# A change to a kernel

A Trainium2 kernel in raw Bass. Each change is traced through the code before it is run; then its result is given, and at the end why.

## The inputs

From the reference program:

~~~python
kernel_name = 'mk_vit_tower_d1_tok_img1024_r4_d50052'
~~~

The reference program's inputs, by name, type and shape:

~~~text
x: float32 [16, 256, 256, 1]
L0_tok_Wa: float32 [1024, 1]
L0_tok_ba: float32 [1]
L0_tok_Wd1: float32 [3072, 3]
L0_tok_bd1: float32 [3]
L0_tok_Wd2: float32 [12288, 3]
L0_tok_bd2: float32 [3]
L0_tok_Wd3: float32 [49152, 3]
L0_tok_bd3: float32 [3]
L0_attn_Wq: float32 [256, 256]
L0_attn_bq: float32 [256]
L0_attn_Wk: float32 [256, 256]
L0_attn_bk: float32 [256]
L0_attn_Wv: float32 [256, 256]
L0_attn_bv: float32 [256]
L0_ffn_w1: float32 [1024, 256]
L0_ffn_b1: float32 [1024]
L0_ffn_w2: float32 [256, 1024]
L0_ffn_b2: float32 [256]
~~~

## The kernel

This version passes the check below. Parts that the changes do not touch are left out, as marked.

~~~python
from contextlib import ExitStack
import numpy as np
import concourse.bass as bass
from concourse import mybir
ALU = mybir.AluOpType
ACT = mybir.ActivationFunctionType
AX_X = mybir.AxisListType.X
F32 = mybir.dt.float32
BF16 = mybir.dt.bfloat16
FP16 = mybir.dt.float16
FP8 = mybir.dt.float8e4
I32 = mybir.dt.int32
P = 128
IMAGES = 16
PAIRS = IMAGES // 2
TOK = 256
E = 256
HEADS = 16
HD = E // HEADS
W = 64
HID = 4 * E
EPS = 1e-5
BIG = 3.0e38
PARTS = ((0, 0), (0, 1), (0, 2), (1, 0), (1, 1), (2, 0))
KROWS = HD * len(PARTS)
VW = HD + 1
XC = 8 * 128
D1, D2, D3, DA = 0, 768, 960, 1008
OFF = dict(load_h=-6, ln1_stats=-4, ln1_rstd=-3, ln1_norm=-2, n1_hi=-2, n1_lo=-1, tr1=0, qt=1, q_rest=3, q_mid=4,
           q_low=5, put_q=6, kt=3, k_rest=5, k_mid=6, k_low=7, put_k=8, get0=8, get1=12, sa=12, v=12, v_again=13, max0=16, mt0=18,
           max1=20, mt1=22, load_res=22, sb=20, pv=21, ae0=25, ae1=29, res=30, ln2_stats=31, ln2_rstd=32, ln2_norm=33,
           n2_hi=34, n2_lo=35, tr2=36, up0=37, up1=38, up2=39, up3=40, down=42, out_add=45, store=46)
TOFF = dict(x_load=-28, wave_cols=-23, wave_rows=-22, wave_2=-21, wave_3=-20, dot0=-21, dot1=-21, dot2=-18, dots_2=-18,
            dots_3=-17, sums=-17, logits=-16, expo=-15, gates=-15, scale_deep=-14, scale_1=-13, merge_3=-13, merge_2=-12,
            merge_lo=-11, merge_hi=-10, merge_even=-9, merge_odd=-8, h_store=-7)
FIRST_SLOT = min(TOFF.values())
FIRST_ROUND, LAST_ROUND = 3, 6
LAST_SLOT = 8 * (IMAGES - 1) + max(OFF.values())
W_GROUPS = (dict(max=-7, scale=-6, split=-5, matrices=(0, 3)), dict(max=9, scale=10, split=11, matrices=(3, 4)))
ONES_ROW = 11
GENERAL = ((0, 0, "up3", 0), (0, 1, "tr1", 1), (1, 1, "qt", 0), (2, 0, "down", 1), (3, 0, "kt", 0), (4, 0, "tr2", 1),
           (4, 1, "v", 0), (5, 0, "up0", 1), (6, 0, "up1", 0), (7, 0, "up2", 1))
BANK = {name: bank for _, _, name, bank in GENERAL}
HI_LO = ((0, 0), (0, 1), (1, 0))
N_SCALE = 2.0 ** 11
W_TOP = 2.0 ** 14
W_LEAST = 2.0 ** -100
class Image:
    def __init__(self, r, c):
        self.r, self.c = r, c
        self.par = c % 2
        self.static = isinstance(r, int)
    def count(self, per, add=0):
        k = per * self.c + add
        return k if self.static else self.r * (2 * per) + k
    def half(self, per, add=0):
        k = per * (self.c // 2) + add
        return k if self.static else self.r * per + k
    def past(self, n):
        return not self.static or self.c >= n
    def back(self, n):
        return Image(self.r, self.c - n)
class Slot:
    def __init__(self, r, s):
        self.r, self.s = r, s
        self.static = isinstance(r, int)
    def image(self, off):
        c, rest = divmod(self.s - off, 8)
        if rest or (self.static and not 0 <= c < IMAGES):
            return None
        return Image(self.r, c)
    def stage(self, name):
        return self.image(OFF[name])
    def heads(self, name):
        for j in range(8):
            i = self.image(OFF[name] + j)
            if i is not None:
                yield i, j
    def pair(self, name):
        k, rest = divmod(self.s - TOFF[name], 16)
        if rest or (self.static and not 0 <= k < PAIRS):
            return None
        return Pair(self.r, k)
class Pair:
    def __init__(self, r, k):
        self.r, self.k = r, k
        self.static = isinstance(r, int)
    def count(self, per, add=0):
        k = per * self.k + add
        return k if self.static else self.r * per + k
    def index(self):
        return self.k if self.static else self.r + self.k
    def past(self, n):
        return not self.static or self.k >= n
def run_slots(engine, body):
    for s in range(FIRST_SLOT, 16 * FIRST_ROUND):
        body(Slot(0, s))
    with engine.Fori(FIRST_ROUND, LAST_ROUND) as r:
        for s in range(16):
            body(Slot(r, s))
    for s in range(16 * LAST_ROUND, LAST_SLOT + 1):
        body(Slot(0, s))
def build(nc, x, wqkv, w1, w2, wtok, small, rows, consts, out):
    h_dram = nc.dram_tensor("h_dram", [IMAGES, TOK, E], F32, kind="Internal").ap()
    qk_dram = nc.dram_tensor("qk_dram", [2, 2, 3, E, TOK], BF16, kind="Internal").ap()
    with ExitStack() as ctx:
        def sb(name, shape, dt=F32):
            return ctx.enter_context(nc.sbuf_tensor(name, shape, dt))
        def ps(name, shape):
            return ctx.enter_context(nc.psum_tensor(name, shape, F32))
        def sem(name):
            return ctx.enter_context(nc.semaphore(name))
        wqkv_sb = sb("wqkv_sb", [P, 3, 2, E])
        w1_sb = sb("w1_sb", [P, 2, HID])
        wqkv_16 = sb("wqkv_16", [P, 2, 3, 2, E], FP16)
        w1_16 = sb("w1_16", [P, 2, 2, HID], FP16)
        w_abs = sb("w_abs", [P, 2, 4])
        w_top = sb("w_top", [4, 4])
        w_diag = sb("w_diag", [4, 2, 4])
        w_scales = sb("w_scales", [P, 2, 4])
        ones4 = sb("ones4", [4, P])
        w_scale = w_scales[:].rearrange("p a m -> p (a m)")
        w2_raw = sb("w2_raw", [P, HID // P, E])
        w2_q = sb("w2_q", [P, HID // P, E], FP8)
        wtok_sb = sb("wtok_sb", [P, 3 * DA + 16])
        small_sb = sb("small_sb", [P, 16])
        rows_sb = sb("rows_sb", [P, 2 * E + 10])
        consts_sb = sb("consts_sb", [P, 2 * P + 20])
        b2_q = sb("b2_q", [P, E], FP16)
        ident_bf = sb("ident_bf", [P, P], BF16)
        ident_16 = sb("ident_16", [P, P], FP16)
        minus_half = sb("minus_half", [P, 2])
        n_scale = sb("n_scale", [P, 2])
        eps = sb("eps", [P, 2])
        ident = consts_sb[:, 0:P]
        same_image = consts_sb[:, P:2 * P]
        logit_scale = consts_sb[:, 2 * P:2 * P + 10]
# ... lines 138 to 140 left out
        bv, b2, logit_bias = rows_sb[:, 0:E], rows_sb[:, E:2 * E], rows_sb[:, 2 * E:2 * E + 10]
# ... lines 142 to 156 left out
        def bands(at, rows_):
            n = rows_ * 16 * rows_
            return [det[:, at + b * n:at + (b + 1) * n].rearrange("p (a b) -> p a b", a=rows_) for b in range(3)]
# ... lines 160 to 170 left out
        stack = [sb(f"stack_{t}", [KROWS + 1, 2, HEADS, TOK], BF16) for t in "qk"]
# ... lines 172 to 188 left out
        n2_16 = sb("n2_16", [P, 2, 2, E], FP16)
        n2t = sb("n2t", [P, 2, 2, TOK], FP16)
        hid_q = sb("hid_q", [P, HID // P, TOK], FP8)
        mlp_q = sb("mlp_q", [P, 2, E], FP16)
        final = sb("final", [P, 2, E])
        ps_a = ps("ps_a", [P, 2, 512])
        ps_b = ps("ps_b", [P, 2, 512])
        ps_o = ps("ps_o", [P, 2, 512])
        ps_g = ps("ps_g", [P, 2, 512])
        row_ps = [ps_o[:, g, 384:512].bitcast(BF16)[0:8, :] for g in range(2)]
        sums_ps = ps_g[:, BANK["up3"], 0:10]
        w_in = sem("w_in")
        tok_w_in = sem("tok_w_in")
        const_in = sem("const_in")
        x_in = sem("x_in")
        h_stored = sem("h_stored")
        h1_in = [sem(f"h1_in{k}") for k in range(2)]
        res_in = [sem(f"res_in{k}") for k in range(2)]
        qk_put = [sem(f"qk_put{k}") for k in range(2)]
        qk_got = [[sem(f"qk_got{g}{k}") for k in range(2)] for g in range(2)]
        row_in = [[sem(f"row_in{g}{k}") for k in range(2)] for g in range(2)]
        stored = sem("stored")
        S = {n: sem(n) for n in (
            "vals_set", "ones_set", "w_ready", "w_abs_in", "w_abs_done", "w_diag_in", "w_scale_done", "w_scale_in", "w_hi", "w_lo",
            "cols_split", "waved", "waved_deep", "dotted", "sums_done", "logits_in", "logits_ok", "expo_done", "scaled", "scaled_deep", "merged",
            "stats1", "rstd1_ready", "n1_ready", "tr1_done", "n1t_ready", "qt_done", "kt_done",
            "q_full", "k_full", "q_high", "k_high", "n1_hi", "n1_lo", "n2_hi", "n2_lo", "scale1", "scale2", "q_rest", "k_rest", "q_mid", "k_mid", "q_low", "k_low",
            "v_done", "vals_in", "vals_ready", "sa_done", "max_done", "neg_max_ready", "mt_done", "row_ready", "ghost_ready",
            "sb_done", "exp_done", "pv_done", "att_half", "h2_ready", "stats2_ready", "rstd2_ready", "n2_ready",
            "tr2_done", "n2t_ready", "up_done", "relu_done", "down_done", "mlp_ready", "final_ready", "pool_step", "eps1", "eps2")}
        emptied = {"tr1": ("n1t_ready", 1, 0), "qt": ("q_full", 1, 0), "kt": ("k_full", 1, 0), "v": ("vals_in", 1, 0),
                   "tr2": ("n2t_ready", 1, 0),
                   "up0": ("relu_done", 4, 0), "up1": ("relu_done", 4, 1), "up2": ("relu_done", 4, 2),
                   "up3": ("relu_done", 4, 3), "down": ("mlp_ready", 1, 0)}
        def wait_bank(pe, slot, stage):
            bank = BANK[stage]
            order = [(s, n) for s, _, n, b in GENERAL if b == bank]
            at = [n for _, n in order].index(stage)
            for back in range(1, 60):
                turn, k = divmod(at - back, len(order))
                s8, name = order[k]
                when = slot.s - slot.s % 8 + 8 * turn + s8
                if slot.static and not 0 <= (when - OFF[name]) // 8 < IMAGES:
                    continue
                sem_name, per, add = emptied[name]
                pe.wait_ge(S[sem_name], Slot(slot.r, when).stage(name).count(per, add + 1))
                return
        def wait_all(engine, *waits):
            ready = [(semaphore, value if isinstance(value, int) else engine.to_reg(value)) for semaphore, value in waits]
            for semaphore, value in ready:
                engine.wait_ge(semaphore, value)
        def wavelet(engine, TT, slot, mine):
            def split_rows(lo, hi, dets, apx):
                TT(apx, lo[:, 0::2, :], lo[:, 1::2, :], ALU.add)
                TT(dets[0], lo[:, 0::2, :], lo[:, 1::2, :], ALU.subtract)
                TT(dets[1], hi[:, 0::2, :], hi[:, 1::2, :], ALU.add)
                return TT(dets[2], hi[:, 0::2, :], hi[:, 1::2, :], ALU.subtract)
            def split_cols(src, lo, hi):
                TT(lo, src[:, :, 0::2], src[:, :, 1::2], ALU.add)
                return TT(hi, src[:, :, 0::2], src[:, :, 1::2], ALU.subtract)
            def merge_rows(a, b, dst):
                TT(dst[:, 0::2, :], a, b, ALU.add)
                TT(dst[:, 1::2, :], a, b, ALU.subtract)
            def merge_cols(lo, hi, dst, op, odd):
                TT(dst[:, :, odd::2], lo, hi, op)
# ... lines 254 to 295 left out
            if (p := slot.pair("merge_even")) is not None and mine(p):
                if p.past(1):
                    engine.wait_ge(h_stored, p.count(64))
                merge_cols(low[:], high[:], merged, ALU.add, 0)
            if (p := slot.pair("merge_odd")) is not None and mine(p):
                merge_cols(low[:], high[:], merged, ALU.subtract, 1)
                engine.drain().then_inc(S["merged"], 1)
        with nc.Block() as block:
            @block.sync
            def _(sp):
                def load_tokens(dst, image, semaphore):
                    src = h_dram[image.c if image.static else image.r * 2 + image.c]
                    sp.dma_start(dst, src.rearrange("(b p) e -> p b e", p=P)).then_inc(semaphore, 16)
                def weights():
                    sp.dma_start(wtok_sb[:], wtok).then_inc(tok_w_in, 16)
                    sp.dma_start(consts_sb[:], consts).then_inc(const_in, 16)
                    sp.dma_start(small_sb[:], small).then_inc(w_in, 16)
                    sp.dma_start(rows_sb[:], rows).then_inc(const_in, 16)
                    sp.dma_start(wqkv_sb[:], wqkv).then_inc(w_in, 16)
                    sp.dma_start(w1_sb[:], w1).then_inc(w_in, 16)
                    sp.dma_start(w2_raw[:], w2).then_inc(w_in, 16)
                def body(slot):
                    for g in range(2):
                        if (i := slot.stage(f"mt{g}")) is not None:
                            sp.wait_ge(S["row_ready"], i.count(2, g + 1))
                            sp.dma_start(stack[0][KROWS:KROWS + 1, i.par, 8 * g:8 * g + 8, :],
                                         neg_max_row[:, g, :]).then_inc(row_in[g][i.par], 16)
                    if (p := slot.pair("h_store")) is not None:
                        sp.wait_ge(S["merged"], p.count(1, 1))
                        for i in range(2):
                            for s in range(2):
                                rows_of = h_dram[p.index() * 2 + i, :, s * P:(s + 1) * P]
                                at = i * W + s * 32
                                sp.dma_start(rows_of.rearrange("(b j) c -> b j c", j=8),
                                             merged[at:at + 32, :, :]).then_inc(h_stored, 16)
                    if (i := slot.stage("load_h")) is not None:
                        wait_all(sp, (h_stored, i.half(64, 64)), *([(S["n1_ready"], i.count(1, -1))] if i.past(2) else []))
                        load_tokens(h1[:, i.par], i, h1_in[i.par])
                    for t, name, ready in ((0, "put_q", "q_low"), (1, "put_k", "k_low")):
                        if (i := slot.stage(name)) is not None:
                            wait_all(sp, (S[ready], i.count(1, 1)),
                                     *([(qk_got[g][i.par], i.half(96)) for g in range(2)] if i.past(2) else []))
                            sp.dma_start(qk_dram[i.par, t].rearrange("s (e p) t -> p s e t", p=P),
                                         parts[t][:]).then_inc(qk_put[i.par], 16)
                    for g in range(2):
                        if (i := slot.stage(f"get{g}")) is not None:
                            wait_all(sp, (qk_put[i.par], i.half(32, 32)),
                                     *([(S["sb_done"], i.count(HEADS, -2 * HEADS + 8 * (g + 1)))] if i.past(2) else []))
                            n = 0
                            for a in range(3):
                                many = len([q for q, _ in PARTS if q == a])
                                for t in range(2):
                                    src = qk_dram[i.par, t, :, g * P:(g + 1) * P, :].rearrange("s (d h) t -> s d (h t)", d=HD)
                                    src = src[a:a + 1].to_broadcast([many, HD, 8 * TOK]) if t == 0 else src[0:many]
                                    dst = stack[t][n * HD:(n + many) * HD, i.par, 8 * g:8 * g + 8, :]
                                    dst = dst.rearrange("p h t -> p (h t)")
                                    sp.dma_start(dst, src).then_inc(qk_got[g][i.par], 16)
                                n += many
                    if (i := slot.stage("load_res")) is not None:
                        if i.past(2):
                            sp.wait_ge(S["h2_ready"], i.count(1, -1))
                        load_tokens(res[:, i.par], i, res_in[i.par])
                    if (i := slot.stage("store")) is not None:
                        sp.wait_ge(S["final_ready"], i.count(1, 1))
                        dst = out[i.c if i.static else i.r * 2 + i.c]
                        sp.dma_start(dst, final[:]).then_inc(stored, 16)
                    if (p := slot.pair("x_load")) is not None:
                        if p.past(1):
                            sp.wait_ge(S["cols_split"], p.count(1))
                        sp.dma_start(xb[:], x[p.index()].rearrange("p (a b) -> p a b", a=8)).then_inc(x_in, 16)
                        if p.static and p.k == 0:
                            weights()
                run_slots(sp, body)
                sp.wait_ge(h_stored, 64 * PAIRS)
                for k in range(2):
                    sp.wait_ge(qk_put[k], 32 * PAIRS)
                sp.wait_ge(stored, 16 * IMAGES)
            @block.gpsimd
            def _(pool):
                nc.gpsimd.memset(minus_half[:], -0.5)
                nc.gpsimd.memset(eps[:], EPS)
                nc.gpsimd.memset(n_scale[:], N_SCALE)
                pool.drain()
                def inverse_std(mv, ve, rs, chain, chain2, i, done):
                    nc.gpsimd.tensor_tensor(ve[:], mv[:, :, 1], eps[:], ALU.add).then_inc(chain, 1)
                    pool.wait_ge(chain, i.count(1, 1))
                    nc.gpsimd.tensor_tensor(ve[:], ve[:], minus_half[:], ALU.pow).then_inc(chain2, 1)
                    pool.wait_ge(chain2, i.count(1, 1))
                    nc.gpsimd.tensor_tensor(rs[:], ve[:], n_scale[:], ALU.mult).then_inc(done, 1)
                def body(slot):
                    if (i := slot.stage("ln1_rstd")) is not None:
                        pool.wait_ge(S["stats1"], i.count(1, 1))
                        if i.past(1):
                            pool.wait_ge(S["n1_ready"], i.count(1))
                        inverse_std(mean_var, var_eps, rstd, S["eps1"], S["scale1"], i, S["rstd1_ready"])
                    if (i := slot.stage("ln2_rstd")) is not None:
                        pool.wait_ge(S["stats2_ready"], i.count(1, 1))
                        if i.past(1):
                            pool.wait_ge(S["n2_ready"], i.count(1))
                        inverse_std(mean_var2, var_eps2, rstd2, S["eps2"], S["scale2"], i, S["rstd2_ready"])
                    for t, name in enumerate("qk"):
                        if (i := slot.stage(f"{name}_low")) is not None:
                            pool.wait_ge(S[f"{name}_mid"], i.count(1, 1))
                            nc.gpsimd.tensor_tensor(parts[t][:, 2], rest[t][:], parts[t][:, 1],
                                                    ALU.subtract).then_inc(S[f"{name}_low"], 1)
                    for n, src, dst in ((1, n1, n1_16), (2, n2, n2_16)):
                        if (i := slot.stage(f"n{n}_lo")) is not None:
                            pool.wait_ge(S[f"n{n}_hi"], i.count(1, 1))
                            nc.gpsimd.tensor_tensor(dst[:, 1], src[:], dst[:, 0], ALU.subtract).then_inc(S[f"n{n}_lo"], 1)
                    if (i := slot.stage("res")) is not None:
                        pool.wait_ge(S["att_half"], i.count(2, 2))
                        pool.wait_ge(res_in[i.par], i.half(16, 16))
                        if i.past(2):
                            pool.wait_ge(S["final_ready"], i.count(1, -1))
                        nc.gpsimd.tensor_tensor(h2[:, i.par], att[:], res[:, i.par], ALU.add).then_inc(S["h2_ready"], 1)
                    if (i := slot.stage("out_add")) is not None:
                        pool.wait_ge(S["mlp_ready"], i.count(1, 1))
                        if i.past(1):
                            pool.wait_ge(stored, i.count(16))
                        nc.gpsimd.tensor_tensor(final[:], mlp_q[:], h2[:, i.par], ALU.add).then_inc(S["final_ready"], 1)
                    wavelet(pool, nc.gpsimd.tensor_tensor, slot, lambda p: not (p.static and p.k == 0))
                run_slots(pool, body)
            @block.scalar
            def _(act):
                def body(slot):
                    for n, group in enumerate(W_GROUPS):
                        if slot.static and slot.s == group["split"]:
                            act.wait_ge(S["w_scale_in"], n + 1)
                            for m in range(*group["matrices"]):
                                whole, split = (wqkv_sb[:, m], wqkv_16[:, 0, m]) if m < 3 else (w1_sb[:], w1_16[:, 0])
                                last = nc.scalar.activation(split, whole, ACT.Copy, scale=w_scale[:, m:m + 1])
                            last.then_inc(S["w_hi"], 1)
                    def wait_up():
                        for n in range(4):
                            if (i := slot.stage(f"up{n}")) is not None:
                                act.wait_ge(S["up_done"], i.count(4, n + 1))
                                if n == 0 and i.past(1):
                                    act.wait_ge(S["down_done"], i.count(1))
# ... lines 434 to 436 left out
                    def row_out(g):
                        if (i := slot.stage(f"mt{g}")) is not None:
                            act.wait_ge(S["mt_done"], i.count(2, g + 1))
                            if i.past(1):
                                act.wait_ge(row_in[g][1 - i.par], i.back(1).half(16, 16))
                            nc.scalar.activation(neg_max_row[:, g, :], row_ps[g], ACT.Copy).then_inc(S["row_ready"], 1)
# ... lines 443 to 457 left out
                    def exponential(k):
                        for i, j in slot.heads("sb"):
                            h = 2 * j + k
                            act.wait_ge(S["sb_done"], i.count(HEADS, h + 1))
                            if i.past(1) or h >= 4:
                                act.wait_ge(S["pv_done"], i.count(HEADS, h - 3))
                            nc.scalar.activation(probs[:, h % 4, :], ps_b[:, h % 2, 0:320], ACT.Exp).then_inc(S["exp_done"], 1)
                    exponential(0)
                    row_out(0)
# ... lines 467 to 506 left out
                        if (i := slot.stage(f"n{n}_hi")) is not None:
                            act.wait_ge(S[f"n{n}_ready"], i.count(1, 1))
                            if i.past(1):
                                act.wait_ge(S[f"tr{n}_done"], i.count(1))
                            nc.scalar.activation(dst[:, 0], src[:], ACT.Copy).then_inc(S[f"n{n}_hi"], 1)
                run_slots(act, body)
            @block.vector
            def _(dve):
                V = nc.vector
                def ones_row():
                    V.memset(stack[1][KROWS:KROWS + 1, :, :, :].bitcast(F32), float(np.array([0x3F803F80], np.uint32).view(np.float32)[0]))
                    dve.drain().then_inc(S["ones_set"], 1)
                def weights_max(n, m0, m1):
                    if n == 0:
                        dve.wait_ge(w_in, 64)
                        V.memset(w_abs[:], 0.0)
                        V.memset(ones4[:], 1.0)
                        V.tensor_copy(ident_bf[:], ident)
                        V.tensor_copy(ident_16[:], ident)
                        dve.drain()
                    flat = wqkv_sb[:].rearrange("p m k e -> p m (k e)") if n == 0 else w1_sb[:].rearrange("p k e -> p (k e)")
                    V.tensor_reduce(w_abs[:, 0, m0:m1], flat, AX_X, ALU.max)
                    V.tensor_reduce(w_abs[:, 1, m0:m1], flat, AX_X, ALU.min)
                    dve.drain()
                    V.tensor_scalar(w_abs[:, 1, m0:m1], w_abs[:, 1, m0:m1], -1.0, None, ALU.mult)
                    dve.drain()
                    V.tensor_tensor(w_abs[:, 0, m0:m1], w_abs[:, 0, m0:m1], w_abs[:, 1, m0:m1], ALU.max)
                    dve.drain().then_inc(S["w_abs_in"], 1)
                def weights_scale(n, m0, m1):
                    dve.wait_ge(S["w_abs_done"], n + 1)
                    V.tensor_reduce(w_top[:, 0:1], ps_b[0:4, 0, 0:P], AX_X, ALU.max)
                    dve.drain()
                    V.tensor_scalar(w_top[:, 1:2], w_top[:, 0:1], W_LEAST, None, ALU.max)
                    dve.drain()
                    V.tensor_scalar(w_top[:, 2:3].bitcast(I32), w_top[:, 1:2].bitcast(I32), 0x7F800000, None, ALU.bitwise_and)
                    dve.drain()
                    V.reciprocal(w_top[:, 3:4], w_top[:, 2:3])
                    dve.drain()
                    V.tensor_scalar(w_diag[:, 0], ident[0:4, 0:4], w_top[:, 3:4], W_TOP, ALU.mult, ALU.mult)
                    V.tensor_scalar(w_diag[:, 1], ident[0:4, 0:4], w_top[:, 2:3], 1.0 / (W_TOP * N_SCALE), ALU.mult, ALU.mult)
                    dve.drain().then_inc(S["w_diag_in"], 1)
                    dve.wait_ge(S["w_scale_done"], n + 1)
                    V.tensor_copy(w_scales[:, :, m0:m1], ps_b[:, 0, 0:8].rearrange("p (a m) -> p a m", a=2)[:, :, m0:m1])
                    dve.drain()
                    if n == 0:
                        V.tensor_scalar(w_scale[:, 4:5], w_scale[:, 4:5], float(HD) ** -0.5, None, ALU.mult)
                        V.tensor_scalar(bq, bq, float(HD) ** -0.5, None, ALU.mult)
                        dve.drain()
                    dve.drain().then_inc(S["w_scale_in"], 1)
                def weights_lo(n, m0, m1):
                    dve.wait_ge(S["w_hi"], n + 1)
                    for m in range(m0, m1):
                        whole, hi, lo = ((wqkv_sb[:, m], wqkv_16[:, 0, m], wqkv_16[:, 1, m]) if m < 3 else
                                         (w1_sb[:], w1_16[:, 0], w1_16[:, 1]))
                        V.scalar_tensor_tensor(out=lo, in0=whole, scalar=w_scale[:, m:m + 1], in1=hi,
                                               op0=ALU.mult, op1=ALU.subtract)
                    if n == 1:
                        V.tensor_copy(w2_q[:], w2_raw[:], saturate=False)
                        V.tensor_copy(b2_q[:], b2)
                    dve.drain().then_inc(S["w_ready"], 1)
                V.memset(ps_a[:], -BIG)
                V.memset(vals[:], 0.0)
                dve.drain()
                for c in (VW - 1, 2 * VW - 1):
                    V.memset(vals[:, :, :, c:c + 1], 1.0)
                V.memset(vals[0:W, :, :, 3 * VW - 1:3 * VW], 1.0)
                V.memset(vals[W:P, :, :, 4 * VW - 1:4 * VW], 1.0)
                dve.drain().then_inc(S["vals_set"], 1)
                def body(slot):
                    if slot.static:
                        for n, group in enumerate(W_GROUPS):
                            for when, step in (("max", weights_max), ("scale", weights_scale), ("split", weights_lo)):
                                if slot.s == group[when]:
                                    step(n, *group["matrices"])
                        if slot.s == ONES_ROW:
                            ones_row()
                    wavelet(dve, V.tensor_tensor, slot, lambda p: p.static and p.k == 0)
                    def maximum(k):
                        for i, j in slot.heads("sa"):
                            h = 2 * j + k
                            dve.wait_ge(S["sa_done"], i.count(HEADS, h + 1))
                            V.tensor_reduce(maxes[:, i.par, :, h], ps_a[:, h % 2, 0:384].rearrange("p (b k) -> p b k", b=2),
                                            AX_X, ALU.max).then_inc(S["max_done"], 1)
                    maximum(0)
                    if (i := slot.stage("ln1_stats")) is not None:
# ... lines 592 to 661 left out
                    for g in range(2):
                        if (i := slot.stage(f"max{g}")) is not None:
                            hs = slice(8 * g, 8 * g + 8)
                            dve.wait_ge(S["max_done"], i.count(HEADS, 8 * g + 8))
                            if g == 0 and i.past(2):
                                dve.wait_ge(S["mt_done"], i.count(2, -2))
# ... lines 668 to 671 left out
                            V.tensor_scalar(ghost_in[:, i.par, :, hs], neg_max[:, i.par, :, hs], 0.0, None,
                                            ALU.min).then_inc(S["neg_max_ready"], 1)
                    for g in range(2):
                        if (i := slot.stage(f"ae{g}")) is not None:
                            dve.wait_ge(S["pv_done"], i.count(HEADS, 8 * g + 8))
                            dve.wait_ge(S["ghost_ready"], i.count(1, 1))
                            if g == 0 and i.past(1):
# ... lines 679 to 718 left out
                    if (i := slot.stage("v")) is not None:
                        dve.wait_ge(S["v_done"], i.count(1, 1))
                        if i.past(2):
                            dve.wait_ge(S["pv_done"], i.count(HEADS, -HEADS))
                        for b in range(2):
                            last = V.scalar_tensor_tensor(
# ... lines 725 to 728 left out
                    if (p := slot.pair("sums")) is not None:
                        dve.wait_ge(S["sums_done"], p.count(1, 1))
                        if p.static and p.k == 0:
                            dve.wait_ge(const_in, 32)
                        V.tensor_tensor(logit[:], sums_ps, logit_scale, ALU.mult).then_inc(S["logits_in"], 1)
                run_slots(dve, body)
            @block.tensor
            def _(pe):
                mm = nc.tensor.matmul
                def general(stage):
                    return ps_g[:, BANK[stage], :]
                def transposes(src, dst):
                    dst = dst.bitcast(FP16).rearrange("p (s e b t) -> p s e b t", s=2, e=2, b=2)
                    for part in range(2):
                        for e in range(2):
                            for b in range(2):
                                last = nc.tensor.transpose(dst[:, part, e, b, :], src[:, part, b, e * P:(e + 1) * P], ident_16[:])
                    return last
                def product(dst, weights, tokens):
                    for n, (a, b) in enumerate(HI_LO):
                        for k in range(2):
                            last = mm(dst, weights(a, k), tokens(b, k), start=(n + k == 0), stop=(n == len(HI_LO) - 1 and k == 1))
                    return last
                def scores_by_query(i, h):
                    q, k, dst = stack[0][0:KROWS, i.par, h, :], stack[1][0:KROWS, i.par, h, :], ps_a[:, h % 2, :]
                    mm(dst[:, 0:128], q[:, 0:128], k[:, 0:128], start=True, stop=True)
                    mm(dst[W:P, 128:192], q[:, 64:128], k[:, 128:192], start=True, stop=True)
                    mm(dst[:, 192:320], q[:, 128:256], k[:, 128:256], start=True, stop=True)
                    mm(dst[W:P, 320:384], q[:, 192:256], k[:, 64:128], start=True, stop=True).then_inc(S["sa_done"], 1)
                def scores_by_key(i, h):
                    q, k, dst = stack[0][:, i.par, h, :], stack[1][:, i.par, h, :], ps_b[:, h % 2, :]
                    mm(dst[:, 0:128], k[:, 0:128], q[:, 0:128], start=True, stop=True)
                    mm(dst[:, 128:256], k[:, 128:256], q[:, 128:256], start=True, stop=True)
                    mm(dst[0:W, 256:320], k[:, 128:192], q[:, 64:128], start=True, stop=True)
                    mm(dst[W:P, 256:320], k[:, 64:128], q[:, 192:256], start=True, stop=True).then_inc(S["sb_done"], 1)
                def attend(i, h):
                    pr, v = probs[:, h % 4, :], vals[:, i.par, h, :]
                    dst = ps_o[:, h // 8, (h % 8) * 2 * VW:(h % 8 + 1) * 2 * VW]
                    mm(dst[:, 0:VW], pr[:, 0:128], v[:, 0:VW], start=(h % 8 == 0), stop=False, skip_group_check=True)
                    mm(dst[:, VW:2 * VW], pr[:, 128:256], v[:, VW:2 * VW], start=False, stop=False, skip_group_check=True)
                    mm(dst[W:P, :], pr[:, 256:320], v[:, 2 * VW:4 * VW], start=False, stop=True,
                       skip_group_check=True).then_inc(S["pv_done"], 1)
                def body(slot):
                    for n, group in enumerate(W_GROUPS):
                        if slot.static and slot.s == group["max"]:
                            pe.wait_ge(S["w_abs_in"], n + 1)
                            nc.tensor.transpose(ps_b[0:4, 0, 0:P], w_abs[:, 0], ident).then_inc(S["w_abs_done"], 1)
                        if slot.static and slot.s == group["scale"]:
                            pe.wait_ge(S["w_diag_in"], n + 1)
                            mm(ps_b[:, 0, 0:8], ones4[:], w_diag[:].rearrange("q a m -> q (a m)"),
                               start=True, stop=True).then_inc(S["w_scale_done"], 1)
                    def heads(j8):
                        for i, j in slot.heads("sb"):
                            h = 2 * j + j8
                            if h % 8 == 0:
                                pe.wait_ge(row_in[h // 8][i.par], i.half(16, 16))
                            if i.past(1) or h >= 2:
                                pe.wait_ge(S["exp_done"], i.count(HEADS, h - 1))
                            if not i.past(2) and h == 0:
                                pe.wait_ge(S["ones_set"], 1)
                            scores_by_key(i, h)
                        for i, j in slot.heads("sa"):
                            h = 2 * j + j8
                            if h % 8 == 0:
                                pe.wait_ge(qk_got[h // 8][i.par], i.half(96, 96))
                            if i.past(1) or h >= 2:
                                pe.wait_ge(S["max_done"], i.count(HEADS, h - 1))
                            else:
                                pe.wait_ge(S["vals_set"], 1)
                            scores_by_query(i, h)
                        for i, j in slot.heads("pv"):
                            h = 2 * j + j8
                            if h == 0:
                                pe.wait_ge(S["vals_ready"], i.count(1, 1))
                            if h % 8 == 0:
                                pe.wait_ge(S["row_ready"], i.count(2, h // 8 + 1))
                            pe.wait_ge(S["exp_done"], i.count(HEADS, h + 1))
                            attend(i, h)
                    def wait_down():
                        if (i := slot.stage("down")) is not None:
                            pe.wait_ge(S["relu_done"], i.count(4, 4))
                            wait_bank(pe, slot, "down")
# ... lines 811 to 826 left out
                    for n, (place, name) in enumerate(stages):
# ... lines 828 to 833 left out
                        if name == "tr1":
                            pe.wait_ge(S["n1_lo"], i.count(1, 1))
                            wait_bank(pe, slot, name)
                            if not i.past(1):
                                pe.wait_ge(S["w_ready"], 1)
                            transposes(n1_16, g).then_inc(S["tr1_done"], 1)
                        elif name in ("qt", "kt"):
# ... lines 841 to 843 left out
                            for e in range(2):
                                dst = g[:, e * TOK:(e + 1) * TOK]
                                if t == 0:
                                    def tokens(part, k):
                                        return n1t[:, i.par, part, k, 0:TOK]
                                else:
                                    dst = dst.rearrange("p (b t) -> p b t", b=2)
                                    def tokens(part, k):
                                        return n1t[:, i.par, part, k, :].rearrange("p (a t) -> p a t", a=2)[:, :, 0:P]
                                last = product(dst, lambda part, k: wqkv_16[:, part, t, k, e * P:(e + 1) * P], tokens)
                            last.then_inc(S[f"{name}_done"], 1)
                        elif name == "v":
                            wait_bank(pe, slot, name)
                            for b, at in ((0, 0), (1, 3 * W)):
                                last = product(g[:, b * E:(b + 1) * E], lambda part, k: n1t[:, i.par, part, k, at:at + P],
                                               lambda part, k: wqkv_16[:, part, 2, k, :])
                            last.then_inc(S["v_done"], 1)
                        elif name == "tr2":
                            pe.wait_ge(S["n2_lo"], i.count(1, 1))
                            if not i.past(1):
                                pe.wait_ge(S["w_ready"], 2)
                            wait_bank(pe, slot, name)
                            transposes(n2_16, g).then_inc(S["tr2_done"], 1)
                        elif name in ("up0", "up1", "up2", "up3"):
                            n = int(name[2])
                            pe.wait_ge(S["n2t_ready"], i.count(1, 1))
                            wait_bank(pe, slot, name)
                            for f in (2 * n, 2 * n + 1):
                                last = product(g[:, (f % 2) * TOK:(f % 2 + 1) * TOK],
                                               lambda part, k: w1_16[:, part, k, f * P:(f + 1) * P],
                                               lambda part, k: n2t[:, part, k, :])
                            last.then_inc(S["up_done"], 1)
                        else:
                            for b in range(2):
                                for f in range(HID // P):
                                    last = mm(g[:, b * E:(b + 1) * E], hid_q[:, f, b * P:(b + 1) * P], w2_q[:, f, :],
                                              start=(f == 0), stop=(f == HID // P - 1))
                            last.then_inc(S["down_done"], 1)
                    if len(stages) == 1 and stages[0][0] == 0:
                        heads(1)
                    if (p := slot.pair("sums")) is not None:
# ... lines 885 to 887 left out
                        wait_bank(pe, Slot(slot.r, slot.s + 1), "up3")
                        mm(sums_ps, same_image, dots[:], start=True, stop=True).then_inc(S["sums_done"], 1)
                run_slots(pe, body)
def kernel(x, L0_tok_Wa, L0_tok_ba, L0_tok_Wd1, L0_tok_bd1, L0_tok_Wd2, L0_tok_bd2, L0_tok_Wd3, L0_tok_bd3,
# ... lines 892 to 896 left out
    def a(v):
        return np.asarray(v)
    strips = np.concatenate([np.arange(0, 16), np.arange(24, 32), np.arange(16, 24)])
    pixels = a(x).reshape(PAIRS, 2, 32, 8, 2, P)[:, :, strips].transpose(0, 1, 4, 2, 3, 5).reshape(PAIRS, P, XC)
    def band_weights(wd, rows_):
        w = a(wd).reshape(3, 32, rows_, 2, 16 * rows_, 3)[:, strips].transpose(5, 3, 1, 0, 2, 4)
        return w.reshape(3, 64, 3 * 16 * rows_ * rows_)
# ... lines 904 to 906 left out
    wtok = np.concatenate([bands, wa], axis=1)
    wtok = np.concatenate([wtok, wtok], axis=0)
    def k_major(w):
        return a(w).T.reshape(-1, P, w.shape[0]).transpose(1, 0, 2)
    def by_partition(v):
        return a(v).reshape(-1, P).T
    def on_all(v):
        return np.broadcast_to(a(v)[None], (P, v.shape[0]))
    def feature_major(w):
        return a(w).reshape(2, 8, HD, -1).transpose(0, 2, 1, 3).reshape(a(w).shape)
    wqkv = np.stack([k_major(feature_major(L0_attn_Wq)), k_major(feature_major(L0_attn_Wk)), k_major(L0_attn_Wv)], axis=1)
    ghosts = np.zeros((P, 2), np.float32)
    ghosts[0:W, 0] = np.arange(W)
    ghosts[0:W, 1] = W - 1 - np.arange(W)
    floor = np.where(ghosts > 0, 0.0, -BIG).astype(np.float32)
    small = np.concatenate([by_partition(feature_major(L0_attn_bq)), by_partition(feature_major(L0_attn_bk)), by_partition(L0_ffn_b1), ghosts, floor], axis=1)
    rows = np.concatenate([on_all(v) for v in (L0_attn_bv, L0_ffn_b2, L0_tok_bd3, L0_tok_bd2, L0_tok_bd1, L0_tok_ba)], axis=1)
    level = np.array([1, 1, 1, 2, 2, 2, 3, 3, 3, 3], np.float32)
    image_of = np.arange(P) // 64
    consts = np.concatenate([np.eye(P, dtype=np.float32), (image_of[:, None] == image_of[None]).astype(np.float32),
                             np.broadcast_to(0.5 ** level, (P, 10)).astype(np.float32),
                             np.broadcast_to(0.25 ** level, (P, 10)).astype(np.float32)], axis=1)
    host = dict(x=pixels, wqkv=wqkv, w1=k_major(L0_ffn_w1), w2=k_major(L0_ffn_w2), wtok=wtok, small=small, rows=rows,
                consts=consts)
    host = {k: np.ascontiguousarray(v) for k, v in host.items()}
    nc = bacc.Bacc("TRN2", target_bir_lowering=False, num_devices=1)
    aps = {k: nc.dram_tensor(k, v.shape, mybir.dt.from_np(v.dtype), kind="ExternalInput").ap() for k, v in host.items()}
    out = nc.dram_tensor("out", [IMAGES, P, 2, E], F32, kind="ExternalOutput").ap()
    build(nc, out=out, **aps)
    got = run_bass_kernel_spmd(nc, [host], core_ids=[0]).results[0]["out"]
    c0c1, c3, c2 = got[:, :, 0], got[:, 0:W, 1], got[:, W:P, 1]
    return np.concatenate([c0c1, c2, c3], axis=1)
~~~

## The check

Each version is built for the chip and then run in the instruction-level simulator with its race detector on. The run must end, and the outputs must be finite and agree with the reference within bounds. A version can fail by a data race, a semaphore race, a deadlock, NaN or inf, wrong values, a read of memory that it has not written, or a refusal by the build. The simulator fills memory that was never written with NaN and refuses most reads of bytes that still belong to an earlier tile.

## Change 1, to the kernel above

~~~diff
--- before.py
+++ after.py
@@ -1,5 +1,4 @@
 from contextlib import ExitStack
-import numpy as np
 import concourse.bass as bass
 from concourse import mybir
 ALU = mybir.AluOpType
@@ -36,8 +35,8 @@
 FIRST_SLOT = min(TOFF.values())
 FIRST_ROUND, LAST_ROUND = 3, 6
 LAST_SLOT = 8 * (IMAGES - 1) + max(OFF.values())
-W_GROUPS = (dict(max=-7, scale=-6, split=-5, matrices=(0, 3)), dict(max=9, scale=10, split=11, matrices=(3, 4)))
-ONES_ROW = 11
+W_GROUPS = (dict(max=-7, scale=-6, split=-5, matrices=(0, 3)), dict(max=21, scale=22, split=23, matrices=(3, 4)))
+W2_SLOT = 24
 GENERAL = ((0, 0, "up3", 0), (0, 1, "tr1", 1), (1, 1, "qt", 0), (2, 0, "down", 1), (3, 0, "kt", 0), (4, 0, "tr2", 1),
            (4, 1, "v", 0), (5, 0, "up0", 1), (6, 0, "up1", 0), (7, 0, "up2", 1))
 BANK = {name: bank for _, _, name, bank in GENERAL}
@@ -100,7 +99,7 @@
             body(Slot(r, s))
     for s in range(16 * LAST_ROUND, LAST_SLOT + 1):
         body(Slot(0, s))
-def build(nc, x, wqkv, w1, w2, wtok, small, rows, consts, out):
+def build(nc, x, wqkv, w1, w2, wtok, small, rows, consts, bf16_ones, out):
     h_dram = nc.dram_tensor("h_dram", [IMAGES, TOK, E], F32, kind="Internal").ap()
     qk_dram = nc.dram_tensor("qk_dram", [2, 2, 3, E, TOK], BF16, kind="Internal").ap()
     with ExitStack() as ctx:
@@ -114,11 +113,10 @@
         w1_sb = sb("w1_sb", [P, 2, HID])
         wqkv_16 = sb("wqkv_16", [P, 2, 3, 2, E], FP16)
         w1_16 = sb("w1_16", [P, 2, 2, HID], FP16)
-        w_abs = sb("w_abs", [P, 2, 4])
-        w_top = sb("w_top", [4, 4])
-        w_diag = sb("w_diag", [4, 2, 4])
+        w_abs = sb("w_abs", [P, 4])
+        w_sum = sb("w_sum", [P, 4])
         w_scales = sb("w_scales", [P, 2, 4])
-        ones4 = sb("ones4", [4, P])
+        ones = sb("ones", [P, P])
         w_scale = w_scales[:].rearrange("p a m -> p (a m)")
         w2_raw = sb("w2_raw", [P, HID // P, E])
         w2_q = sb("w2_q", [P, HID // P, E], FP8)
@@ -209,7 +207,7 @@
         row_in = [[sem(f"row_in{g}{k}") for k in range(2)] for g in range(2)]
         stored = sem("stored")
         S = {n: sem(n) for n in (
-            "vals_set", "ones_set", "w_ready", "w_abs_in", "w_abs_done", "w_diag_in", "w_scale_done", "w_scale_in", "w_hi", "w_lo",
+            "vals_set", "w_ready", "w_abs_in", "w_sum_done", "w_scale_in", "w_hi", "w_lo",
             "cols_split", "waved", "waved_deep", "dotted", "sums_done", "logits_in", "logits_ok", "expo_done", "scaled", "scaled_deep", "merged",
             "stats1", "rstd1_ready", "n1_ready", "tr1_done", "n1t_ready", "qt_done", "kt_done",
             "q_full", "k_full", "q_high", "k_high", "n1_hi", "n1_lo", "n2_hi", "n2_lo", "scale1", "scale2", "q_rest", "k_rest", "q_mid", "k_mid", "q_low", "k_low",
@@ -312,6 +310,9 @@
                     sp.dma_start(small_sb[:], small).then_inc(w_in, 16)
                     sp.dma_start(rows_sb[:], rows).then_inc(const_in, 16)
                     sp.dma_start(wqkv_sb[:], wqkv).then_inc(w_in, 16)
+                    for k in range(2):
+                        sp.dma_start(stack[1][KROWS:KROWS + 1, k].rearrange("p h t -> p (h t)").bitcast(F32),
+                                     bf16_ones[k:k + 1, :]).then_inc(w_in, 16)
                     sp.dma_start(w1_sb[:], w1).then_inc(w_in, 16)
                     sp.dma_start(w2_raw[:], w2).then_inc(w_in, 16)
                 def body(slot):
@@ -513,45 +514,31 @@
             @block.vector
             def _(dve):
                 V = nc.vector
-                def ones_row():
-                    V.memset(stack[1][KROWS:KROWS + 1, :, :, :].bitcast(F32), float(np.array([0x3F803F80], np.uint32).view(np.float32)[0]))
-                    dve.drain().then_inc(S["ones_set"], 1)
                 def weights_max(n, m0, m1):
                     if n == 0:
-                        dve.wait_ge(w_in, 64)
+                        dve.wait_ge(w_in, 96)
                         V.memset(w_abs[:], 0.0)
-                        V.memset(ones4[:], 1.0)
+                        V.memset(ones[:], 1.0)
                         V.tensor_copy(ident_bf[:], ident)
                         V.tensor_copy(ident_16[:], ident)
                         dve.drain()
                     flat = wqkv_sb[:].rearrange("p m k e -> p m (k e)") if n == 0 else w1_sb[:].rearrange("p k e -> p (k e)")
-                    V.tensor_reduce(w_abs[:, 0, m0:m1], flat, AX_X, ALU.max)
-                    V.tensor_reduce(w_abs[:, 1, m0:m1], flat, AX_X, ALU.min)
-                    dve.drain()
-                    V.tensor_scalar(w_abs[:, 1, m0:m1], w_abs[:, 1, m0:m1], -1.0, None, ALU.mult)
-                    dve.drain()
-                    V.tensor_tensor(w_abs[:, 0, m0:m1], w_abs[:, 0, m0:m1], w_abs[:, 1, m0:m1], ALU.max)
+                    V.tensor_reduce(w_abs[:, m0:m1], flat, AX_X, ALU.max, apply_absolute_value=True)
                     dve.drain().then_inc(S["w_abs_in"], 1)
                 def weights_scale(n, m0, m1):
-                    dve.wait_ge(S["w_abs_done"], n + 1)
-                    V.tensor_reduce(w_top[:, 0:1], ps_b[0:4, 0, 0:P], AX_X, ALU.max)
+                    dve.wait_ge(S["w_sum_done"], n + 1)
+                    V.tensor_scalar(w_sum[:, m0:m1], ps_b[:, 0, m0:m1], W_LEAST, None, ALU.max)
                     dve.drain()
-                    V.tensor_scalar(w_top[:, 1:2], w_top[:, 0:1], W_LEAST, None, ALU.max)
+                    V.tensor_scalar(w_sum[:, m0:m1].bitcast(I32), w_sum[:, m0:m1].bitcast(I32), 0x7F800000, None,
+                                    ALU.bitwise_and)
                     dve.drain()
-                    V.tensor_scalar(w_top[:, 2:3].bitcast(I32), w_top[:, 1:2].bitcast(I32), 0x7F800000, None, ALU.bitwise_and)
+                    V.reciprocal(w_scales[:, 0, m0:m1], w_sum[:, m0:m1])
+                    V.tensor_scalar(w_scales[:, 1, m0:m1], w_sum[:, m0:m1], 1.0 / (W_TOP * N_SCALE), None, ALU.mult)
                     dve.drain()
-                    V.reciprocal(w_top[:, 3:4], w_top[:, 2:3])
-                    dve.drain()
-                    V.tensor_scalar(w_diag[:, 0], ident[0:4, 0:4], w_top[:, 3:4], W_TOP, ALU.mult, ALU.mult)
-                    V.tensor_scalar(w_diag[:, 1], ident[0:4, 0:4], w_top[:, 2:3], 1.0 / (W_TOP * N_SCALE), ALU.mult, ALU.mult)
-                    dve.drain().then_inc(S["w_diag_in"], 1)
-                    dve.wait_ge(S["w_scale_done"], n + 1)
-                    V.tensor_copy(w_scales[:, :, m0:m1], ps_b[:, 0, 0:8].rearrange("p (a m) -> p a m", a=2)[:, :, m0:m1])
-                    dve.drain()
+                    V.tensor_scalar(w_scales[:, 0, m0:m1], w_scales[:, 0, m0:m1], W_TOP, None, ALU.mult)
                     if n == 0:
                         V.tensor_scalar(w_scale[:, 4:5], w_scale[:, 4:5], float(HD) ** -0.5, None, ALU.mult)
                         V.tensor_scalar(bq, bq, float(HD) ** -0.5, None, ALU.mult)
-                        dve.drain()
                     dve.drain().then_inc(S["w_scale_in"], 1)
                 def weights_lo(n, m0, m1):
                     dve.wait_ge(S["w_hi"], n + 1)
@@ -560,9 +547,10 @@
                                          (w1_sb[:], w1_16[:, 0], w1_16[:, 1]))
                         V.scalar_tensor_tensor(out=lo, in0=whole, scalar=w_scale[:, m:m + 1], in1=hi,
                                                op0=ALU.mult, op1=ALU.subtract)
-                    if n == 1:
-                        V.tensor_copy(w2_q[:], w2_raw[:], saturate=False)
-                        V.tensor_copy(b2_q[:], b2)
+                    dve.drain().then_inc(S["w_ready"], 1)
+                def second_weights():
+                    V.tensor_copy(w2_q[:], w2_raw[:], saturate=False)
+                    V.tensor_copy(b2_q[:], b2)
                     dve.drain().then_inc(S["w_ready"], 1)
                 V.memset(ps_a[:], -BIG)
                 V.memset(vals[:], 0.0)
@@ -578,8 +566,8 @@
                             for when, step in (("max", weights_max), ("scale", weights_scale), ("split", weights_lo)):
                                 if slot.s == group[when]:
                                     step(n, *group["matrices"])
-                        if slot.s == ONES_ROW:
-                            ones_row()
+                        if slot.s == W2_SLOT:
+                            second_weights()
                     wavelet(dve, V.tensor_tensor, slot, lambda p: p.static and p.k == 0)
                     def maximum(k):
                         for i, j in slot.heads("sa"):
@@ -772,11 +760,7 @@
                     for n, group in enumerate(W_GROUPS):
                         if slot.static and slot.s == group["max"]:
                             pe.wait_ge(S["w_abs_in"], n + 1)
-                            nc.tensor.transpose(ps_b[0:4, 0, 0:P], w_abs[:, 0], ident).then_inc(S["w_abs_done"], 1)
-                        if slot.static and slot.s == group["scale"]:
-                            pe.wait_ge(S["w_diag_in"], n + 1)
-                            mm(ps_b[:, 0, 0:8], ones4[:], w_diag[:].rearrange("q a m -> q (a m)"),
-                               start=True, stop=True).then_inc(S["w_scale_done"], 1)
+                            mm(ps_b[:, 0, 0:4], ones[:], w_abs[:], start=True, stop=True).then_inc(S["w_sum_done"], 1)
                     def heads(j8):
                         for i, j in slot.heads("sb"):
                             h = 2 * j + j8
@@ -785,7 +769,7 @@
                             if i.past(1) or h >= 2:
                                 pe.wait_ge(S["exp_done"], i.count(HEADS, h - 1))
                             if not i.past(2) and h == 0:
-                                pe.wait_ge(S["ones_set"], 1)
+                                pe.wait_ge(w_in, 96)
                             scores_by_key(i, h)
                         for i, j in slot.heads("sa"):
                             h = 2 * j + j8
@@ -861,7 +845,7 @@
                         elif name == "tr2":
                             pe.wait_ge(S["n2_lo"], i.count(1, 1))
                             if not i.past(1):
-                                pe.wait_ge(S["w_ready"], 2)
+                                pe.wait_ge(S["w_ready"], 3)
                             wait_bank(pe, slot, name)
                             transposes(n2_16, g).then_inc(S["tr2_done"], 1)
                         elif name in ("up0", "up1", "up2", "up3"):
@@ -926,8 +910,9 @@
     consts = np.concatenate([np.eye(P, dtype=np.float32), (image_of[:, None] == image_of[None]).astype(np.float32),
                              np.broadcast_to(0.5 ** level, (P, 10)).astype(np.float32),
                              np.broadcast_to(0.25 ** level, (P, 10)).astype(np.float32)], axis=1)
+    bf16_ones = np.full((2, HEADS * TOK // 2), 0x3F803F80, np.uint32).view(np.float32)
     host = dict(x=pixels, wqkv=wqkv, w1=k_major(L0_ffn_w1), w2=k_major(L0_ffn_w2), wtok=wtok, small=small, rows=rows,
-                consts=consts)
+                consts=consts, bf16_ones=bf16_ones)
     host = {k: np.ascontiguousarray(v) for k, v in host.items()}
     nc = bacc.Bacc("TRN2", target_bir_lowering=False, num_devices=1)
     aps = {k: nc.dram_tensor(k, v.shape, mybir.dt.from_np(v.dtype), kind="ExternalInput").ap() for k, v in host.items()}
~~~

### Trace

1. The hunks, in order.
- The line `import numpy as np` is removed from the top of the file.
- `W_GROUPS`: group 1 moves from slots 9/10/11 to 21/22/23; `ONES_ROW` gives way to `W2_SLOT = 24`.
- `build` gains the DRAM input `bf16_ones`.
- SBUF: `w_abs` becomes [P, 4]; `w_sum` [P, 4] and `ones` [P, P] are new; `w_top`, `w_diag`, `ones4` go.
- Semaphores: `ones_set`, `w_abs_done`, `w_diag_in`, `w_scale_done` go; `w_sum_done` is new.
- `weights()`: two new DMAs into row 96 of `stack[1]`, each adding 16 to `w_in`.
- DVE: `ones_row` goes; the `w_in` wait becomes 96; one reduce with `apply_absolute_value=True`; `weights_scale` reads `ps_b[:, 0, m0:m1]`; one `dve.drain()` goes.
- `second_weights` takes the `w2_q` and `b2_q` copies and adds a third `w_ready` increment, at slot 24.
- PE: transpose and diagonal matmul become one `mm(ps_b[:, 0, 0:4], ones[:], w_abs[:])`; `ones_set` wait becomes `w_in >= 96`; `tr2` waits for `w_ready >= 3`.
- Host: `bf16_ones` is built with `np.full`.

2. The import. The host part of `kernel` still calls `np.asarray`, `np.concatenate` and the new `np.full`. The printed header no longer binds `np`. The original header also has no import of `bacc` or `run_bass_kernel_spmd`, which `kernel` uses, so those names are bound in lines left out (892 to 896) or supplied from outside. Whether `np` is bound there too cannot be read. The change removes the only printed use of `np` inside `build` (in `ones_row`), which fits an import that `kernel` makes for itself. The step stays open and carries no verdict.

3. `w_in`. The increments are `small`, `wqkv`, two ones rows, `w1`, `w2`: 6 × 16 = 96. Both waits ask for 96, the full count, so every transfer has landed. The ones DMA writes one partition, 16 × 256 bf16 = 8192 bytes = 2048 fp32; the source row holds `HEADS * TOK // 2` = 2048. The `get` DMAs write rows 0 to 95 only, so row 96 is disjoint from them. The reader `scores_by_key` waits on `w_in >= 96` at h = 0 of images 0 and 1.

4. The new matmul's operands. `ones` [128, 128] and `w_abs` [128, 4] are fp32 in SBUF, and the output is 4 fp32 columns of PSUM. Both are memset at n = 0, ahead of a drain and `w_abs_in`. The result is the sum of the per-partition maxima, at least the true maximum and at most 128 times it, so the scaled weights stay below 2^15 and fit fp16. Up to seven bits of range are given up, but the hi/lo split still holds the value closely. No overflow follows.

5. Group 0 in `ps_b`. The matmul runs at slot -7, the DVE read at slot -6 after `w_sum_done >= 1`. The first `scores_by_key` is at slot `OFF["sb"]` = 20. Before it, PE waits on `w_ready >= 1` at `tr1` (slot 0), which DVE raises in `weights_lo` after the read and several drains. This use is ordered.

6. Group 1 in `ps_b`. Does the move to slot 21 put it among the score matmuls? `heads("sb")` for image 0 covers slots 20 to 27, two heads each, with `dst = ps_b[:, h % 2, :]`. PE's order is:
- slot 20: `scores_by_key` h = 0 writes `ps_b[:, 0, 0:320]`; h = 1 writes bank 1.
- slot 21, first lines of `body`: `pe.wait_ge(S["w_abs_in"], 2)`, then `mm(ps_b[:, 0, 0:4], ...)`.
- slot 21, `heads(0)`: `exp_done >= h - 1` = 1, then h = 2 writes `ps_b[:, 0, 0:320]`.

ScalarE reads `ps_b[:, 0, 0:320]` for h = 0 after `sb_done >= 1`, and raises `exp_done` to 1. The weight matmul writes columns 0 to 3 of that region. PE waits on `exp_done >= 1` only at h = 2, which comes after the weight matmul; h = 1 has `h >= 2` false and no wait. `pv` for image 0 starts at slot 21, also later in the body.

7. Could `w_abs_in >= 2` order it indirectly? DVE raises it in `weights_max(1)` at the start of its slot 21. Its earlier waits would have to follow ScalarE's `exponential(0)` of slot 20. That call is followed by `row_out(0)` and later work, so only a ScalarE increment from slot 20 or after would serve. Stages at slot 20 with offset ≡ 4 mod 8 include `ln1_stats` image 3, `q_mid` image 2, `v` and `sa` image 1, `max1` image 0. The printed DVE waits there are on PE semaphores (`sa_done`, `v_done`, `pv_done`) and `max_done`; `v_done` for image 1 follows PE's h = 0 matmuls but says nothing about the exp finishing. Part of the DVE body is left out (592 to 661), so an indirect order cannot be excluded; none is printed. On the printed lines this is a write against an unordered read in one PSUM bank. The Trainium skill, page "PSUM — Partial Sum Buffer", states that a TensorE write and a ScalarE read in the same bank and quadrant collide.

8. The second conflict. DVE reads the sum at slot 22: `V.tensor_scalar(w_sum[:, 3:4], ps_b[:, 0, 3:4], ...)` after `w_sum_done >= 2`. PE's next write to bank 0 is h = 2, `mm(dst[:, 0:128], ...)`, in slot 21, covering column 3. Its only wait is `exp_done >= 1`. ScalarE's exp of h = 0 lies in slot 20 and does not depend on DVE's slot 22, so nothing makes h = 2 wait for the DVE read. PE continues in slot 21 with `sa` heads of image 1 (j = 1, h = 2, 3), which wait on `max_done` from DVE slots up to 20; those come after the h = 2 write and cannot hold it. In the other direction, DVE's slot 21 `maximum(0)` waits on `sa_done` for image 1 h = 2, issued after `scores_by_key` h = 2. Matmuls complete in program order, as the Trainium skill, page "TensorE: Matmul & The Clock Gate", states. So h = 2 has overwritten column 3 before DVE reaches slot 22, and DVE reads a score instead of the weight sum. That access is ordered but wrong on every schedule: the scale of `w1` becomes garbage. A negative score gives `W_LEAST`, a scale of 2^114, and inf in `w1_16`; it also differs by partition. That read at slot 22 also shares bank 0 with the h = 2 exp and the h = 4 matmuls with no semaphore between them.

9. The removed drain in `weights_scale`. After the drain that follows the reciprocal, three instructions touch `w_scales[:, 0, 0:3]`, `w_scale[:, 4:5]` and `bq`. These are disjoint, and each input was written before that drain, so no same-engine hazard remains.

10. `w_ready`. Increments come at slots -5, 23 and 24, reaching 3; `tr2` of image 0 is at slot 36. All slots are below 48 and therefore static. ScalarE at slot 23 waits for `w_scale_in >= 2` from DVE slot 22, and DVE slot 23 waits for `w_hi >= 2`. The chain runs forward in slots, with no cycle in the printed lines.

11. Weighing. Steps 3, 4, 5, 9 and 10 close; step 2 rests on unseen lines. The earliest fault is the weight matmul at slot 21 against the exp read of h = 0 in `ps_b` bank 0. Next comes the DVE read at slot 22, unordered against ScalarE and PE in the same bank, and only then the inf in `w1_16` at slot 23. The race detector is expected to stop the run at the first of these.

Verdict before the run: it fails with a data race (chance of passing: 3 in 100).

### Result

The version failed with a data race.

~~~text
PsumBankConflict: PSUM bank conflict (core 0): PE WRITE(ps_b) and the earlier Activation READ(ps_b) both use PSUM bank 2, partitions 0-31, and nothing orders them: the earlier instruction is Activation instruction #41 and engine PE is only synchronized with Activation instructions through #39.
Prior Instruction I-1358 : ACT Activation wait:S[sb_done]>=1 out=[dt.float32@probs_set:[[1280, 128], [1, 320]]] in=[dt.float32@ps_b_set:[[1024, 128], [1, 320]], 0, 1, 0] func=ActivationFunctionType.Exp  update:S[exp_done]++1
Current Instruction I-4526 :  PE Matmult wait:S[w_abs_in]>=2 out=[dt.float32@ps_b_set:[[1024, 128], [1, 4]]] in=[dt.float32@w_abs_set:[[4, 128], [1, 4]], dt.float32@ones_set:[[128, 128], [1, 128]]] start_tensor_calc=True stop_tensor_calc=True tile_size=(128, 128) tile_position=(0, 0)  update:S[w_sum_done]++1
~~~

## Trying a fix

Step 6 found this: PE I-4526, waiting only for w_abs_in>=2, writes ps_b in PSUM bank 2 against the exp read I-1358, Activation #41, where PE is synchronized through #39. Group 1 must finish with ps_b before slot 20, which cures step 8's read too.

~~~diff
--- before.py
+++ after.py
@@ -36,5 +36,5 @@
 FIRST_ROUND, LAST_ROUND = 3, 6
 LAST_SLOT = 8 * (IMAGES - 1) + max(OFF.values())
-W_GROUPS = (dict(max=-7, scale=-6, split=-5, matrices=(0, 3)), dict(max=21, scale=22, split=23, matrices=(3, 4)))
+W_GROUPS = (dict(max=-7, scale=-6, split=-5, matrices=(0, 3)), dict(max=16, scale=17, split=18, matrices=(3, 4)))
 W2_SLOT = 24
 GENERAL = ((0, 0, "up3", 0), (0, 1, "tr1", 1), (1, 1, "qt", 0), (2, 0, "down", 1), (3, 0, "kt", 0), (4, 0, "tr2", 1),
~~~

The sum is written at slot 16 and read at slot 17. DVE raises max_done 13 in slot 18, after that read, and PE waits for it at h = 14 in slot 19, before the first score enters ps_b at slot 20. The w_ready counts stay 1, 2, 3, and the waits still run forward in slots. The remaining risk is a left-out line that uses ps_b at these slots, or a numerical fault that the race hid; both look small. Chance of passing: 90 in 100.

The patched version passed the check.

The run confirms that slots 16 to 18 for group 1 pass the check; the patched version was not run on a chip. The patch cures the fault without a new wait and keeps the single matmul; it gives up the later slots 21 to 23, while `W2_SLOT = 24` stays. "Group 1 must finish with ps_b before slot 20" is too strong: a bank of `ps_g`, taken with `wait_bank` and held until DVE's read, would be another place.

## Why change 1 failed

The rule is in the Trainium skill, page "PSUM — Partial Sum Buffer": two engines on one bank and quadrant need a semaphore between them. A chip is exposed too: a collision error, or score columns 0 to 3 overwritten before the exp reads them (not run).

Before the change `ps_b` bank 0 was borrowed at slots 9 and 10. DVE read it before raising `ones_set` at slot 11, which PE awaited before h = 0.

The trace in hindsight. Steps 6 and 7 decided it, naming the very pair that was reported.

Step 7 has one false item: it lists `pv_done` among DVE's slot 20 waits. `v` there is image 1, `i.past(2)` is false, and `ae0`, `ae1` first occur at slots 25 and 29, so no printed `pv_done` wait falls there. Step 1 undercounts the drains: two leave `weights_max` and four leave `weights_scale`, not one; this had no bearing on the failure.

Step 7 rested on left-out DVE lines; the message settles that they give no indirect order. Step 2 rested on left-out lines; the run reached simulation, so `np` is bound. Step 8's overwrite follows from the code; its inf in `w1_16` was not shown by a run. The patched version passed, so the faults of steps 6 and 8 hid no further one that the check finds.

To carry over. When a one-off matmul that borrows a PSUM bank is moved to another slot, list that bank's regular users around the new slot. Check that the write is ordered after the previous reader, and the next write after the result's reader. Either order may come from a direct wait or from a chain of waits, as `max_done` gives it in the patched version.
